# Final feed-forward block: PSUM banks dealt out again so that gate and up rotate over three banks each

A Trainium2 kernel in raw Bass, reviewed for correctness before it was run.

## The reference

~~~python
import numpy as np
import jax
import jax.numpy as jnp
def _softmax(x, axis=-1):
    return jax.nn.softmax(x, axis=axis)
def _gelu(x):
    return jax.nn.gelu(x, approximate=True)
def _silu(x):
    return jax.nn.silu(x)
def _sigmoid(x):
    return jax.nn.sigmoid(x)
def _layernorm(x, axis=-1, eps=1e-05):
    m = jnp.mean(x, axis=axis, keepdims=True)
    v = jnp.var(x, axis=axis, keepdims=True)
    return (x - m) / jnp.sqrt(v + eps)
def _scatter_add(tgt, idx, src, axis=0):
    return tgt.at[idx].add(src)
def _segment_sum(src, seg, n):
    return jax.ops.segment_sum(src, seg, n)
kernel_name = 'mk_perceiver_d1_seqx_r4_ead9d0'
def setup_inputs(seed: int=0):
    np.random.seed(seed)
    _w = jnp.asarray
    def _rec_inputs():
        import jax
        import jax.numpy as jnp
        _rk = jax.random.key(seed)
        x = -0.0003929 + 0.9999 * jax.random.normal(jax.random.fold_in(_rk, 1), (64, 32, 256), jnp.float32)
        _lenS = 32 - jax.random.randint(jax.random.fold_in(_rk, 7), (64,), 0, max(1, 32 // 4) + 1, jnp.int32)
        _lenS2 = 257 - jax.random.randint(jax.random.fold_in(_rk, 8), (64,), 0, max(1, 257 // 4) + 1, jnp.int32)
        _ctx_1024P = jax.random.normal(jax.random.fold_in(_rk, 11), (64, 16, 256), jnp.float32)
        _ctx_1024c = jax.random.dirichlet(jax.random.fold_in(_rk, 511), 0.3 * jnp.ones((16,), jnp.float32), (64, 257))
        _ctx_1024t = jnp.einsum('bsk,bkd->bsd', _ctx_1024c, _ctx_1024P)
        _ctx_1024t = _ctx_1024t * jax.lax.rsqrt(jnp.mean(jnp.square(_ctx_1024t)) + 1e-12) * 0.953939
        ctx_1024 = 2.81802e-05 + 1.00001 * (_ctx_1024t + 0.3 * jax.random.normal(jax.random.fold_in(_rk, 611), (64, 257, 256), jnp.float32))
        return (x, ctx_1024)
    x, ctx_1024 = _rec_inputs()
    def _L0_xattn_setup():
        import jax, jax.numpy as jnp
        import numpy as np
        B, SQ, SV, D = (8, 512, 512, 256)
        key = jax.random.key(seed)
        kq, kv = jax.random.split(key)
        query = jax.random.normal(kq, (B, SQ, D), dtype=jnp.float32)
        value = jax.random.normal(kv, (B, SV, D), dtype=jnp.float32)
        return {'query': query, 'value': value}
    _L0_xattn_all = _L0_xattn_setup()
    _L0_xattn_in = {k: v for k, v in _L0_xattn_all.items() if k in ()}
    del _L0_xattn_all
    def _L0_attn_setup():
        import jax, jax.numpy as jnp
        import numpy as np
        B, L, D, H, F = (2, 256, 256, 16, 1024)
        DH = D // H
        EPS = 1e-06
        def _layernorm(x, g, b, eps=1e-05):
            m = jnp.mean(x, axis=-1, keepdims=True)
            v = jnp.mean((x - m) ** 2, axis=-1, keepdims=True)
            return (x - m) / jnp.sqrt(v + eps) * g + b
        def _decoder_layer(inputs, Wq, bq, Wk, bk, Wv, bv, Wo, bo, ln1_g, ln1_b, W1, b1, W2, b2, ln2_g, ln2_b):
            Bn, Ln, Dn = inputs.shape
            def heads(W, b):
                return (inputs @ W + b).reshape(Bn, Ln, H, DH).transpose(0, 2, 1, 3)
            q = jax.nn.sigmoid(heads(Wq, bq))
            k = jax.nn.sigmoid(heads(Wk, bk))
            v = heads(Wv, bv)
            normal = (jnp.arange(Ln, dtype=jnp.float32) + 1.0)[None, None, :]
            sink_in = normal / jnp.einsum('bhld,bhld->bhl', q + EPS, jnp.cumsum(k, axis=2) + EPS)
            src_out = normal / jnp.einsum('bhld,bhld->bhl', k + EPS, jnp.cumsum(q, axis=2) + EPS)
            cons_sink = jnp.einsum('bhld,bhld->bhl', q + EPS, jnp.cumsum(k * src_out[..., None], axis=2) + EPS) / normal
            cons_src = jnp.einsum('bhld,bhld->bhl', k + EPS, jnp.cumsum(q * sink_in[..., None], axis=2) + EPS) / normal
            cons_src = jnp.clip(cons_src, -1.0, 1.0)
            sink_alloc = jax.nn.sigmoid(cons_sink)
            cons_src = jnp.exp(cons_src)
            src_comp = cons_src / jnp.cumsum(cons_src, axis=-1) * normal
            qs = q * (sink_in / normal)[..., None]
            vs = v * src_comp[..., None]
            kv = jnp.cumsum(jnp.einsum('bhld,bhlm->bhldm', k, vs), axis=2)
            x = jnp.einsum('bhld,bhldm->bhlm', qs, kv) * sink_alloc[..., None]
            x = x.transpose(0, 2, 1, 3).reshape(Bn, Ln, Dn)
            attn = x @ Wo + bo
            h = _layernorm(inputs + attn, ln1_g, ln1_b)
            ffn = jax.nn.gelu(h @ W1 + b1, approximate=False) @ W2 + b2
            return _layernorm(h + ffn, ln2_g, ln2_b)
        key = jax.random.key(seed)
        ks = jax.random.split(key, 12)
        def w(k, shape):
            return jax.random.normal(k, shape, dtype=jnp.float32) * 0.02
        return {'inputs': jax.random.normal(ks[0], (B, L, D), dtype=jnp.float32), 'attn_mask': jnp.zeros((L, L), dtype=jnp.bool_), 'Wq': w(ks[1], (D, D)), 'bq': jnp.zeros((D,), jnp.float32), 'Wk': w(ks[2], (D, D)), 'bk': jnp.zeros((D,), jnp.float32), 'Wv': w(ks[3], (D, D)), 'bv': jnp.zeros((D,), jnp.float32), 'Wo': w(ks[4], (D, D)), 'bo': jnp.zeros((D,), jnp.float32), 'ln1_g': jnp.ones((D,), jnp.float32), 'ln1_b': jnp.zeros((D,), jnp.float32), 'W1': w(ks[5], (D, F)), 'b1': jnp.zeros((F,), jnp.float32), 'W2': w(ks[6], (F, D)), 'b2': jnp.zeros((D,), jnp.float32), 'ln2_g': jnp.ones((D,), jnp.float32), 'ln2_b': jnp.zeros((D,), jnp.float32)}
    _L0_attn_all = _L0_attn_setup()
    _L0_attn_in = {k: v for k, v in _L0_attn_all.items() if k in ('attn_mask', 'Wq', 'bq', 'Wk', 'bk', 'Wv', 'bv', 'Wo', 'bo', 'ln1_g', 'ln1_b', 'W1', 'b1', 'W2', 'b2', 'ln2_g', 'ln2_b')}
    del _L0_attn_all
    def _L0_ffn_setup():
        import jax, jax.numpy as jnp
        import numpy as np
        QMAX = 127.0
        def _ste_round(v):
            return v + jax.lax.stop_gradient(jnp.round(v) - v)
        def _act_fake_quant(x, clip_factor):
            scale = jax.nn.sigmoid(clip_factor) * jnp.max(jnp.abs(x)) / QMAX
            return jnp.clip(_ste_round(x / scale), -QMAX - 1.0, QMAX) * scale
        def _weight_fake_quant(w):
            scale = jnp.max(jnp.abs(w), axis=1, keepdims=True) / QMAX
            return jnp.clip(_ste_round(w / scale), -QMAX - 1.0, QMAX) * scale
        key = jax.random.key(seed)
        k1, k2, k3, k4 = jax.random.split(key, 4)
        B, S, H, I = (8, 2048, 256, 704)
        return {'x': jax.random.normal(k1, (B, S, H), dtype=jnp.float32), 'clip_x': jnp.full((1,), 4.0, dtype=jnp.float32), 'clip_down': jnp.full((1,), 4.0, dtype=jnp.float32), 'w_gate': jax.random.normal(k2, (I, H), dtype=jnp.float32) * 0.02, 'w_up': jax.random.normal(k3, (I, H), dtype=jnp.float32) * 0.02, 'w_down': jax.random.normal(k4, (H, I), dtype=jnp.float32) * 0.02}
    _L0_ffn_all = _L0_ffn_setup()
    _L0_ffn_in = {k: v for k, v in _L0_ffn_all.items() if k in ('clip_x', 'clip_down', 'w_gate', 'w_up', 'w_down')}
    del _L0_ffn_all
    return {'x': x, 'ctx_1024': ctx_1024, 'L0_attn_attn_mask': _L0_attn_in['attn_mask'], 'L0_attn_Wq': _L0_attn_in['Wq'], 'L0_attn_bq': _L0_attn_in['bq'], 'L0_attn_Wk': _L0_attn_in['Wk'], 'L0_attn_bk': _L0_attn_in['bk'], 'L0_attn_Wv': _L0_attn_in['Wv'], 'L0_attn_bv': _L0_attn_in['bv'], 'L0_attn_Wo': _L0_attn_in['Wo'], 'L0_attn_bo': _L0_attn_in['bo'], 'L0_attn_ln1_g': _L0_attn_in['ln1_g'], 'L0_attn_ln1_b': _L0_attn_in['ln1_b'], 'L0_attn_W1': _L0_attn_in['W1'], 'L0_attn_b1': _L0_attn_in['b1'], 'L0_attn_W2': _L0_attn_in['W2'], 'L0_attn_b2': _L0_attn_in['b2'], 'L0_attn_ln2_g': _L0_attn_in['ln2_g'], 'L0_attn_ln2_b': _L0_attn_in['ln2_b'], 'L0_ffn_clip_x': _L0_ffn_in['clip_x'], 'L0_ffn_clip_down': _L0_ffn_in['clip_down'], 'L0_ffn_w_gate': _L0_ffn_in['w_gate'], 'L0_ffn_w_up': _L0_ffn_in['w_up'], 'L0_ffn_w_down': _L0_ffn_in['w_down']}
def reference(x, ctx_1024, L0_attn_attn_mask, L0_attn_Wq, L0_attn_bq, L0_attn_Wk, L0_attn_bk, L0_attn_Wv, L0_attn_bv, L0_attn_Wo, L0_attn_bo, L0_attn_ln1_g, L0_attn_ln1_b, L0_attn_W1, L0_attn_b1, L0_attn_W2, L0_attn_b2, L0_attn_ln2_g, L0_attn_ln2_b, L0_ffn_clip_x, L0_ffn_clip_down, L0_ffn_w_gate, L0_ffn_w_up, L0_ffn_w_down):
    import jax
    import jax.numpy as jnp
    def _L0_xattn_ref(query, value):
        import jax, jax.numpy as jnp
        import numpy as np
        B, SQ, SV, D = (8, 512, 512, 256)
        scores = jnp.einsum('bqd,bkd->bqk', query, value)
        distribution = jax.nn.softmax(scores, axis=-1)
        attention = jnp.einsum('bqk,bkd->bqd', distribution, value)
        return attention
    def _L0_attn_ref(inputs, attn_mask, Wq, bq, Wk, bk, Wv, bv, Wo, bo, ln1_g, ln1_b, W1, b1, W2, b2, ln2_g, ln2_b):
        import jax, jax.numpy as jnp
        import numpy as np
        B, L, D, H, F = (2, 256, 256, 16, 1024)
        DH = D // H
        EPS = 1e-06
        def _layernorm(x, g, b, eps=1e-05):
            m = jnp.mean(x, axis=-1, keepdims=True)
            v = jnp.mean((x - m) ** 2, axis=-1, keepdims=True)
            return (x - m) / jnp.sqrt(v + eps) * g + b
        def _decoder_layer(inputs, Wq, bq, Wk, bk, Wv, bv, Wo, bo, ln1_g, ln1_b, W1, b1, W2, b2, ln2_g, ln2_b):
            Bn, Ln, Dn = inputs.shape
            def heads(W, b):
                return (inputs @ W + b).reshape(Bn, Ln, H, DH).transpose(0, 2, 1, 3)
            q = jax.nn.sigmoid(heads(Wq, bq))
            k = jax.nn.sigmoid(heads(Wk, bk))
            v = heads(Wv, bv)
            normal = (jnp.arange(Ln, dtype=jnp.float32) + 1.0)[None, None, :]
            sink_in = normal / jnp.einsum('bhld,bhld->bhl', q + EPS, jnp.cumsum(k, axis=2) + EPS)
            src_out = normal / jnp.einsum('bhld,bhld->bhl', k + EPS, jnp.cumsum(q, axis=2) + EPS)
            cons_sink = jnp.einsum('bhld,bhld->bhl', q + EPS, jnp.cumsum(k * src_out[..., None], axis=2) + EPS) / normal
            cons_src = jnp.einsum('bhld,bhld->bhl', k + EPS, jnp.cumsum(q * sink_in[..., None], axis=2) + EPS) / normal
            cons_src = jnp.clip(cons_src, -1.0, 1.0)
            sink_alloc = jax.nn.sigmoid(cons_sink)
            cons_src = jnp.exp(cons_src)
            src_comp = cons_src / jnp.cumsum(cons_src, axis=-1) * normal
            qs = q * (sink_in / normal)[..., None]
            vs = v * src_comp[..., None]
            kv = jnp.cumsum(jnp.einsum('bhld,bhlm->bhldm', k, vs), axis=2)
            x = jnp.einsum('bhld,bhldm->bhlm', qs, kv) * sink_alloc[..., None]
            x = x.transpose(0, 2, 1, 3).reshape(Bn, Ln, Dn)
            attn = x @ Wo + bo
            h = _layernorm(inputs + attn, ln1_g, ln1_b)
            ffn = jax.nn.gelu(h @ W1 + b1, approximate=False) @ W2 + b2
            return _layernorm(h + ffn, ln2_g, ln2_b)
        return _decoder_layer(inputs, Wq, bq, Wk, bk, Wv, bv, Wo, bo, ln1_g, ln1_b, W1, b1, W2, b2, ln2_g, ln2_b)
    def _L0_ffn_ref(x, clip_x, clip_down, w_gate, w_up, w_down):
        import jax, jax.numpy as jnp
        import numpy as np
        QMAX = 127.0
        def _ste_round(v):
            return v + jax.lax.stop_gradient(jnp.round(v) - v)
        def _act_fake_quant(x, clip_factor):
            scale = jax.nn.sigmoid(clip_factor) * jnp.max(jnp.abs(x)) / QMAX
            return jnp.clip(_ste_round(x / scale), -QMAX - 1.0, QMAX) * scale
        def _weight_fake_quant(w):
            scale = jnp.max(jnp.abs(w), axis=1, keepdims=True) / QMAX
            return jnp.clip(_ste_round(w / scale), -QMAX - 1.0, QMAX) * scale
        xq = _act_fake_quant(x, clip_x[0])
        gate = jnp.einsum('bsh,ih->bsi', xq, _weight_fake_quant(w_gate))
        up = jnp.einsum('bsh,ih->bsi', xq, _weight_fake_quant(w_up))
        h = _act_fake_quant(jax.nn.silu(gate) * up, clip_down[0])
        return jnp.einsum('bsi,hi->bsh', h, _weight_fake_quant(w_down))
    x = x + _L0_xattn_ref(_layernorm(x, axis=-1), ctx_1024)
    x = x + _L0_attn_ref(_layernorm(x, axis=-1), L0_attn_attn_mask, L0_attn_Wq, L0_attn_bq, L0_attn_Wk, L0_attn_bk, L0_attn_Wv, L0_attn_bv, L0_attn_Wo, L0_attn_bo, L0_attn_ln1_g, L0_attn_ln1_b, L0_attn_W1, L0_attn_b1, L0_attn_W2, L0_attn_b2, L0_attn_ln2_g, L0_attn_ln2_b)
    x = x + _L0_ffn_ref(_layernorm(x, axis=-1), L0_ffn_clip_x, L0_ffn_clip_down, L0_ffn_w_gate, L0_ffn_w_up, L0_ffn_w_down)
    return x
_drawn_inputs = setup_inputs
def setup_inputs(seed=0):
    import zlib
    import numpy as np
    out = dict(_drawn_inputs(seed))
    spreads = {'L0_attn_bq': (0.0, 0.8),
     'L0_attn_bk': (0.0, 0.8),
     'L0_attn_bv': (0.0, 0.8),
     'L0_attn_bo': (0.0, 0.1),
     'L0_attn_ln1_g': (1.0, 0.2),
     'L0_attn_ln1_b': (0.0, 0.1),
     'L0_attn_b1': (0.0, 0.616),
     'L0_attn_b2': (0.0, 0.1),
     'L0_attn_ln2_g': (1.0, 0.2),
     'L0_attn_ln2_b': (0.0, 0.1)}
    factors = {'L0_attn_Wq': 8.0,
     'L0_attn_Wk': 8.0,
     'L0_attn_Wv': 4.264,
     'L0_attn_Wo': 3.443,
     'L0_ffn_w_gate': 5.14,
     'L0_ffn_w_up': 4.87,
     'L0_ffn_w_down': 4.832}
    for name, (base, spread) in spreads.items():
        noise = np.random.default_rng([zlib.crc32(name.encode()), seed]).standard_normal(out[name].shape)
        drawn = base * np.exp(spread * noise) if base else spread * noise
        out[name] = jnp.asarray(drawn.astype(out[name].dtype))
    for name, factor in factors.items():
        out[name] = (out[name] * factor).astype(out[name].dtype)
    return out
~~~

## The kernel before

This version passed the check below.

Parts that the change does not touch are left out, as marked.

~~~python
from contextlib import ExitStack
import numpy as np
import concourse.bass as bass
from concourse import mybir
F32 = mybir.dt.float32
BF16 = mybir.dt.bfloat16
ALU = mybir.AluOpType
ACT = mybir.ActivationFunctionType
AX = mybir.AxisListType
P = 128
B, LQ, D = 64, 32, 256
S = 257
H, DH = 16, 16
F = 1024
I = 704
BG = P // LQ
G = B // BG
DK = D // P
KT = (S - 1) // P
FT = F // P
IT = -(-I // P)
IP = IT * P
IL = I - (IT - 1) * P
GC = 4
C = G // GC
TC = GC * P
EPS_LN, EPS_FLOW = 1e-5, 1e-6
QMAX = 127.0
ARENA = 17000
MAGIC = 1.5 * 2.0 ** 23
ROWS = ["bq", "bk", "bv", "bo", "b2", "ln1_g", "ln1_b", "ln2_g", "ln2_b"]
def program(nc, x, ctx_kv, wqkv, wo, rows, b1, w1, w2, clips, wg, wu, wd, consts, out):
    es = ExitStack()
    with es:
        def sb(name, shape, dt=F32):
            return es.enter_context(nc.sbuf_tensor(name, shape, dt))
        def sem(name):
            return es.enter_context(nc.semaphore(name))
        bank = [es.enter_context(nc.psum_tensor(f"bank{i}", [P, 512], F32)) for i in range(8)]
# ... lines 40 to 62 left out
        h_all = sb("h_all", [P, G, D])
        work = sb("work", [P, 2 * FT * TC])
        gT = work[:, FT * TC:].rearrange("p (f t) -> p f t", f=FT)
        wgT = sb("wgT", [P, DK, IP], BF16)
        wuT = sb("wuT", [P, DK, IP], BF16)
        wdT = sb("wdT", [P, IT, D], BF16)
        stat = sb("stat", [P, GC, 6])
        mv = sb("mv", [P, GC, 2])
# ... lines 71 to 104 left out
        def each(g, n=1):
            return bass.ds(g * n, n)
        passed = sem("passed")
        consts_in, tails_in, weights_in = sem("consts_in"), sem("tails_in"), sem("weights_in")
# ... lines 109 to 113 left out
        NKV = 4
        B_DVE, BY_ACT = 1, (0, 2, 3)
        XF = 4
# ... lines 117 to 129 left out
        B_S, B_P, B_A = 4, 5, 6
        kv_first_in = [sem(f"kv_first_in{s}") for s in range(NKV)]
        kv_in = [sem(f"kv_in{s}") for s in range(NKV)]
        KV_DMAS = 1 + BG
# ... lines 134 to 144 left out
        def rsqrt_var(pool, g, s, mv_made, ve_made, mean_out, mean_made, rstd_out, rstd_made):
            done(pool, mv_made, g)
            pool.sem_inc(passed, 1)
            nc.gpsimd.tensor_scalar(ve[:, s:s + 1], mv[:, s, 1:2], EPS_LN, None, ALU.add).then_inc(ve_made, 1)
            nc.gpsimd.tensor_copy(mean_out[:, each(g)], mv[:, s, 0:1]).then_inc(mean_made, 1)
            done(pool, ve_made, g)
# ... lines 151 to 162 left out
        with nc.Block() as block:
            @block.sync
            def _(sp):
                def load(g, s):
# ... lines 167 to 170 left out
                    for b in range(BG):
                        sp.dma_start(tail[s][b * LQ:(b + 1) * LQ, :],
                                     ctx_kv[each(g * BG + b), S - 1, :].to_broadcast([LQ, D])).then_inc(kv_in[s], 16)
                sp.dma_start(cst[:], consts).then_inc(consts_in, 16)
                sp.dma_start(x_all[:, 0:XF, :], x_tok[:, 0:XF, :]).then_inc(x_first_in, 16)
# ... lines 176 to 417 left out
            HT = P // DH
            HA = 6
# ... lines 420 to 451 left out
            B_QK, B_SUM, B_HEADS, B_V, B_K, B_Q, B_X, B_WO = range(8)
            by_head = "p (h d) -> p h d"
            def spread_heads(ap, n):
                return ap.unsqueeze(2).to_broadcast([P, n, DH])
            def block_of(b):
                return slice(b * LQ, (b + 1) * LQ)
# ... lines 458 to 460 left out
            h_new = a.take(GC * D).rearrange("p (g d) -> p g d", g=GC)
            hT = a.take(DK * TC).rearrange("p (k t) -> p k t", k=DK)
            h_end = a.at
            h_raw_made, h_gain_made, h_made, h_kept, h_turned = (
                sem(n) for n in ("h_raw_made", "h_gain_made", "h_made", "h_kept", "h_turned"))
            def spread_groups(ap):
                return ap.unsqueeze(1).to_broadcast([P, GC, D])
            def h_norm(dve, g):
                done(dve, r_rstd, g + GC - 1)
# ... lines 470 to 601 left out
            def _(act):
# ... lines 603 to 623 left out
                def part_heads(g, s):
                    done(act, q_turned, g)
                    past(act, heads_made, g, 1)
                    for h in range(HA):
                        nc.scalar.mul(q_heads[:, :, h, :], bank[B_Q][:, 0:D].rearrange("p (k t) -> p k t", k=DK),
                                      head_of[:, h:h + 1]).then_inc(q_heads_by_act, 1)
                def place(g, s):
# ... lines 631 to 664 left out
            def _(pool):
# ... lines 666 to 668 left out
                def add_eps(g, s):
                    done(pool, qk_made, g)
                    past(pool, terms2_made, g, 2)
                    nc.gpsimd.tensor_tensor(qk_eps[s], qk[s], eps_flow[:, 0:1].to_broadcast([P, 2 * D]),
                                            ALU.add).then_inc(qk_eps_made, 1)
                def rsqrt_r(g, s):
                    rsqrt_var(pool, g, s, r_mv, r_ve, meanr_of, r_mean, rstdr_of, r_rstd)
                def scale_v(g, s):
# ... lines 677 to 680 left out
                    for e in range(2):
                        nc.gpsimd.tensor_tensor(to[:, :, 3 * DH * e:3 * DH * e + DH],
                                                vv[s].rearrange("p (m e d) -> p m e d", e=2, d=DH)[:, :, e, :],
                                                comp.rearrange("p (m e) -> p m e", e=2)[:, :, e:e + 1].to_broadcast([P, H // 2, DH]),
                                                ALU.mult).then_inc(vs_made, 1)
                def step(g, s):
# ... lines 687 to 704 left out
            def _(dve):
# ... lines 706 to 741 left out
                def part_heads(g, s):
                    done(dve, q_turned, g)
                    past(dve, heads_made, g, 1)
                    for h in range(HA, HT):
                        nc.vector.tensor_scalar(q_heads[:, :, h, :], bank[B_V][:, 0:D].rearrange("p (k t) -> p k t", k=DK),
                                                head_of[:, h:h + 1], None, ALU.mult).then_inc(q_heads_by_dve, 1)
                def sum_inverse(g, s):
                    done(dve, src_summed, g)
# ... lines 750 to 755 left out
                def mask(g, s):
                    done(dve, heads_made, g)
                    past(dve, placed_by_act, g, 1, 2)
                    nc.vector.tensor_tensor(qk_blocks, bank[B_HEADS][:].rearrange("p (h t) -> p h t", h=H),
                                            causal_block.unsqueeze(1).to_broadcast([P, H, LQ]), ALU.mult).then_inc(masked, 1)
                def place(g, s, b):
                    done(dve, masked, g)
# ... lines 763 to 845 left out
            wd_q = a.take(DK * IP // 2).bitcast(BF16).rearrange("p (k i) -> p k i", k=DK)
            turned_weights = [t[:, k, :] for t in (wgT, wuT) for k in range(DK)] + \
                [wdT[:, 4 * n:min(4 * n + 4, IT), :].rearrange("p t d -> p (t d)") for n in range(-(-IT // 4))]
            gu_in, wd_in = sem("gu_in"), sem("wd_in")
            hT_made = sem("hT_made")
# ... lines 851 to 858 left out
            ymax = sb("ymax", [P, G])
            wscale = sb("wscale", [P, 2 * IT + DK])
            def under_way(g, stage):
                return not isinstance(g, int) or 0 <= g - stage < G
            def chunk(c):
                return bass.ds(c * GC, GC)
            @block.sync
            def _(sp):
# ... lines 867 to 873 left out
            def _(pe):
                def turn_h(c):
                    done(pe, h_made, c, GC)
                    past(pe, hT_made, c, 1, DK)
                    for k in range(DK):
                        for j in range(GC):
                            m = pe.transpose(bank[2 + k][:, j * P:(j + 1) * P], h_new[:, j, k * P:(k + 1) * P], ident)
                        m.then_inc(h_turned, GC // DK)
                def up(c):
                    done(pe, hT_made, c, DK)
                    for f in range(FT):
# ... lines 885 to 914 left out
                        for j, block_in in enumerate(of_bank):
                            m = pe.transpose(bank[6 + n % 2][:].bitcast(BF16)[:, j * P:(j + 1) * P], block_in, ident_b[:])
                        m.then_inc(w_turned, 1)
                def step(c, s):
                    up(c)
                    if isinstance(c, int) and c == C - 1:
                        turn_weights()
                    down(c, (0, 1))
                    if exists(c, 1, C):
                        turn_h(c + 1)
                    down(c, (2, 3))
                turn_h(0)
                pe.wait_ge(ffn_in, 16 * FFN_WEIGHTS)
                steps(pe, step, C, 1, 1, 1)
            @block.scalar
            def _(act):
                def copy_hT(c):
                    for k in range(DK):
                        act.wait_ge(h_turned, GC * c + GC // DK * (k + 1))
                        nc.scalar.copy(hT[:, k, :], bank[2 + k][:]).then_inc(hT_made, 1)
                def step(c, s):
                    for f in range(FT):
                        act.wait_ge(up_made, FT * c + f + 1)
                        if f == 0:
                            past(act, down_made, c, 1, GC)
                        nc.scalar.activation(gT[:, f, :], bank[f % 2][:], ACT.Gelu, bias=b1_sb[:, f:f + 1]).then_inc(gelu_made, 1)
                    if exists(c, 1, C):
                        copy_hT(c + 1)
                copy_hT(0)
                act.wait_ge(ffn_in, 16 * FFN_WEIGHTS)
                steps(act, step, C, 1, 1, 1)
            @block.gpsimd
            def _(pool):
                def h_part(g):
                    h_times_gain(pool, g)
                    h_keep(g)
                def h_keep(g):
                    done(pool, h_made, g + GC - 1)
                    nc.gpsimd.tensor_tensor(h_all[:, bass.ds(g, GC), :], h_new, spread_groups(row_of["b2"]),
                                            ALU.add).then_inc(h_kept, GC)
                    here = x_all[:, bass.ds(g, GC), :]
                    nc.gpsimd.tensor_tensor(here, here, spread_groups(row_of["ln2_b"]), ALU.add).then_inc(shifted, GC)
                def root(g, s, mv_made, mvs, ves, ve_made, rs, rs_made):
                    done(pool, mv_made, g)
                    pool.sem_inc(passed, 1)
                    nc.gpsimd.tensor_scalar(ves[:, s:s + 1], mvs[:, s, 1:2], EPS_LN, None, ALU.add).then_inc(ve_made, 1)
                    done(pool, ve_made, g)
                    nc.gpsimd.tensor_tensor(rs[:, s:s + 1], ves[:, s:s + 1], minus_half[:, 0:1], ALU.pow).then_inc(rs_made, 1)
                def gain(g, s):
                    done(pool, f_raw_made, g)
                    nc.gpsimd.tensor_tensor(f_gain[:, s, :], f_raw[:, s, :], row_of["ln2_g"], ALU.mult).then_inc(f_gain_made, 1)
                def step(g, s):
                    if under_way(g, 1):
                        gain(g - 1, (s - 1) % GC)
                    if under_way(g, 0):
                        root(g, s, f_mv_made, f_mv, f_ve, f_ve_made, f_rs, f_rstd)
                    if under_way(g, 2):
                        root(g - 2, (s - 2) % GC, x2_mv_made, x2_mv, x2_ve, x2_ve_made, x2_rs, x2_rstd)
                    if s == GC - 1 and exists(g, GC + 1):
                        h_part(g + GC + 1)
                h_keep(0)
                h_part(GC)
                steps(pool, step, G, GC, GC, 2 * GC)
                for g in range(G, G + 3):
                    step(g, g % GC)
            @block.vector
            def _(dve):
                def h_part(g):
                    h_norm(dve, g)
                    h_plus_bias(dve, g)
                def add_h(g, s):
                    done(dve, down_made, g)
                    done(dve, h_kept, g)
                    nc.vector.tensor_tensor(f_new[:, s, :], bank[4 + s % 2][:, 0:D], h_all[:, g, :], ALU.add).then_inc(f_made, 1)
                def norm_f(g, s):
                    done(dve, f_rstd, g)
                    nc.vector.tensor_scalar(f_raw[:, s, :], f_new[:, s, :], f_mv[:, s, 0:1], f_rs[:, s:s + 1],
                                            ALU.subtract, ALU.mult).then_inc(f_raw_made, 1)
                def stats(g, s, made, src, dst, stats_made):
                    done(dve, made, g)
                    dve.sem_inc(passed, 1)
                    nc.vector.bn_stats(dst[:, s, :], src).then_inc(stats_made, 1)
                def moments(g, s, stats_made, src, dst, mv_made):
                    done(dve, stats_made, g)
                    dve.sem_inc(passed, 1)
                    nc.vector.bn_aggr(dst[:, s, :], src[:, s, :]).then_inc(mv_made, 1)
                def add_x(g, s):
                    done(dve, shifted, g)
                    done(dve, f_gain_made, g)
                    nc.vector.tensor_tensor(x_all[:, g, :], f_gain[:, s, :], x_all[:, g, :], ALU.add).then_inc(x2_made, 1)
                def norm_x(g, s):
                    done(dve, x2_rstd, g)
                    nc.vector.tensor_scalar(h_all[:, g, :], x_all[:, g, :], x2_mv[:, s, 0:1],
                                            x2_rs[:, s:s + 1], ALU.subtract, ALU.mult).then_inc(y3_made, 1)
                def max_y(g, s):
                    done(dve, y3_made, g)
                    nc.vector.tensor_reduce(ymax[:, each(g)], h_all[:, g, :], AX.X, ALU.max,
                                            apply_absolute_value=True)
                def round_weights():
                    for t in (wg_raw, wu_raw):
                        nc.vector.memset(t[IL:P, IT - 1, :], 0.0).then_inc(w_padded, 1)
                    dve.wait_ge(gu_in, 16 * 4)
                    dve.wait_ge(wd_in, 16)
                    dve.wait_ge(w_padded, 2)
                    raws = ((wg_raw, 0, IT), (wu_raw, IT, IT), (wd_raw, 2 * IT, DK))
                    for t, at, n in raws:
                        nc.vector.tensor_reduce(wmax[:, at:at + n], t, AX.X, ALU.max,
                                                apply_absolute_value=True).then_inc(wmax_made, 1)
                    dve.wait_ge(wmax_made, 3)
                    nc.vector.tensor_scalar(wscale[:], wmax, 1.0 / QMAX, None, ALU.mult).then_inc(wscale_made, 1)
                    dve.wait_ge(wscale_made, 1)
                    nc.vector.reciprocal(winv, wscale[:]).then_inc(winv_made, 1)
                    dve.wait_ge(winv_made, 1)
                    for n in range(2):
                        nc.vector.memset(winv[IL:P, (n + 1) * IT - 1:(n + 1) * IT], 0.0).then_inc(winv_made, 1)
                    dve.wait_ge(winv_made, 3)
                    for t, at, n in raws:
                        for j in range(n):
                            nc.vector.tensor_scalar(t[:, j, :], t[:, j, :], winv[:, at + j:at + j + 1], QMAX,
                                                    ALU.mult, ALU.min).then_inc(w_scaled, 1)
                    dve.wait_ge(w_scaled, 2 * IT + DK)
                    for t, at, n in raws:
                        nc.vector.tensor_scalar(t, t, -QMAX - 1.0, MAGIC, ALU.max, ALU.add).then_inc(w_rounded, 1)
                    dve.wait_ge(w_rounded, 3)
                    nc.vector.memset(wd_q[:, :, I:IP], 0.0).then_inc(w_quantised, 1)
                    for q, t in ((wg_q, wg_raw), (wu_q, wu_raw), (wd_q[:, :, 0:I], wd_raw)):
                        nc.vector.tensor_scalar(q, t, -MAGIC, None, ALU.add).then_inc(w_quantised, 1)
                def copy_weights():
                    for n, dst in enumerate(turned_weights):
                        dve.wait_ge(w_turned, n + 1)
                        nc.vector.tensor_copy(dst, bank[6 + n % 2][:].bitcast(BF16)[:, 0:dst.free_size()]).then_inc(w_copied, 1)
                def step(g, s):
                    s1, s2, s3 = ((s - n) % GC for n in (1, 2, 3))
                    if under_way(g, 0):
                        add_h(g, s)
                    if under_way(g, 1):
                        norm_f(g - 1, s1)
                    if under_way(g, 0):
                        stats(g, s, f_made, f_new[:, s, :], f_stat, f_stats)
                    if under_way(g, 2):
                        add_x(g - 2, s2)
                    if under_way(g, 0):
                        moments(g, s, f_stats, f_stat, f_mv, f_mv_made)
                    if under_way(g, 3):
                        norm_x(g - 3, s3)
                    if under_way(g, 2):
                        stats(g - 2, s2, x2_made, x_all[:, g - 2, :], x2_stat, x2_stats)
                    if under_way(g, 3):
                        max_y(g - 3, s3)
                    if under_way(g, 2):
                        moments(g - 2, s2, x2_stats, x2_stat, x2_mv, x2_mv_made)
                    if s == GC - 1 and exists(g, GC + 1):
                        h_part(g + GC + 1)
                    if isinstance(g, int) and g == G - GC - 1:
                        copy_weights()
                h_part(GC)
                round_weights()
                steps(dve, step, G, GC, GC, 2 * GC)
                for g in range(G, G + 3):
                    step(g, g % GC)
        GU = 2
        U, TU = G // GU, GU * P
        a = Arena(arena)
        hid = a.take(IT * G * P).rearrange("p (t n) -> p t n", t=IT)
        xq = [a.take(GC * D // 2).bitcast(BF16).rearrange("p (g d) -> p g d", g=GC) for _ in range(2)]
        xqT = a.take(DK * G * P // 2).bitcast(BF16).rearrange("p (k t) -> p k t", k=DK)
        w = Arena(work, IT * G * P // 2)
        gate = [w.take(TC) for _ in range(3)]
        up = w.take(TC)
        hq = work[:, 0:IT * G * P // 2].bitcast(BF16).rearrange("p (t n) -> p t n", t=IT)
        out_scale = r_all[:, 0, :]
        scaled = [r_all[:, 1 + n, :] for n in range(4)]
        hmax = sb("hmax", [P, IT * C])
        xmax_row, xmax_all, scale_x, inv_x, hmax_row, hmax_all, scale_h, inv_h = (
            sb(n, [P, 1]) for n in ("xmax_row", "xmax_all", "scale_x", "inv_x", "hmax_row", "hmax_all", "scale_h", "inv_h"))
        scale_gu = sb("scale_gu", [P, 2 * IT])
        xmax_made, xmax_spread, scale_x_made, inv_x_made, scale_gu_made = (
            sem(n) for n in ("xmax_made", "xmax_spread", "scale_x_made", "inv_x_made", "scale_gu_made"))
        x_cut, x_rounded, xq_made, xq_turned, xqT_made = (
            sem(n) for n in ("x_cut", "x_rounded", "xq_made", "xq_turned", "xqT_made"))
        gate_up_made, gate_made, up_copied, hid_by_dve, hid_by_pool, hmax_made = (
            sem(n) for n in ("gate_up_made", "gate_made", "up_copied", "hid_by_dve", "hid_by_pool", "hmax_made"))
        hmax_row_made, hmax_spread, scale_h_made, inv_h_made, wd_spread, out_scale_made = (
            sem(n) for n in ("hmax_row_made", "hmax_spread", "scale_h_made", "inv_h_made", "wd_spread", "out_scale_made"))
        h_cut, h_rounded, hq_made, h_down, down_scaled, result_made, result_out = (
            sem(n) for n in ("h_cut", "h_rounded", "hq_made", "h_down", "down_scaled", "result_made", "result_out"))
        POOL_TILES = (0, 3)
        def of_pool(n):
            return n % IT in POOL_TILES
        def made(eng, n):
            eng.wait_ge(hid_by_pool if of_pool(n) else hid_by_dve, sum(of_pool(m) == of_pool(n) for m in range(n + 1)))
        out_tok = out.rearrange("(u g b) l d -> u (b l) g d", b=BG, g=GU)
        with nc.Block() as block:
            @block.sync
            def _(sp):
                def store(u, s):
                    done(sp, result_made, u, GU)
                    sp.dma_start(out_tok[u], x_all[:, bass.ds(u * GU, GU), :]).then_inc(result_out, 16)
                steps(sp, store, U, 2, 0, 0)
                sp.wait_ge(result_out, 16 * U)
            @block.tensor
            def _(pe):
                def turn(c, s):
                    done(pe, xq_made, c)
                    past(pe, xqT_made, c, 2)
                    for k in range(DK):
                        for j in range(GC):
                            m = pe.transpose(bank[s][:].bitcast(BF16)[:, (k * GC + j) * P:(k * GC + j + 1) * P],
                                             xq[s][:, j, k * P:(k + 1) * P], ident_b[:])
                    m.then_inc(xq_turned, 1)
                def gate_up(c, s):
                    done(pe, xqT_made, c)
                    for t in range(IT):
                        n = IT * c + t - 2
                        if n >= 0:
                            pe.wait_ge(gate_made, n + 1)
                            if of_pool(n):
                                pe.wait_ge(up_copied, sum(map(of_pool, range(n + 1))))
                            else:
                                made(pe, n)
                        for b, w in ((2, wgT), (4, wuT)):
                            for k in range(DK):
                                m = pe.matmul(bank[b + t % 2][:], w[:, k, t * P:(t + 1) * P], xqT[:, k, bass.ds(c * TC, TC)],
                                              start=(k == 0), stop=(k == DK - 1))
                        m.then_inc(gate_up_made, 1)
                def step(c, s):
                    gate_up(c, s)
                    if exists(c, 1, C):
                        turn(c + 1, 1 - s)
                def down(u, s):
                    done(pe, hq_made, u)
                    for j in range(GU):
                        past(pe, down_scaled, u, 2, GU)
                        for t in range(IT):
                            m = pe.matmul(bank[GU * s + j][:, 0:D], hq[:, t, bass.ds(u * TU + j * P, P)], wdT[:, t, :],
                                          start=(t == 0), stop=(t == IT - 1))
                        m.then_inc(h_down, 1)
                for k in range(DK):
                    m = pe.matmul(bank[7][:, k * P:(k + 1) * P], wscale[:, 2 * IT + k:2 * IT + k + 1].to_broadcast([P, P]),
                                  ident, start=(k == 0), stop=(k == DK - 1), skip_group_check=True)
                m.then_inc(wd_spread, 1)
                turn(0, 0)
                for c in range(C):
                    step(c, c % 2)
                steps(pe, down, U, 2, 2, 0)
            @block.scalar
            def _(act):
                def cut(c, s):
                    done(act, x_rounded, c)
                    past(act, xq_turned, c, 2)
                    nc.scalar.add(xq[s], h_all[:, chunk(c), :], -MAGIC).then_inc(x_cut, 1)
                def copy_xqT(c, s):
                    done(act, xq_turned, c)
                    nc.scalar.copy(xqT[:, :, bass.ds(c * TC, TC)],
                                   bank[s][:].bitcast(BF16).rearrange("p (k t) -> p k t", k=DK)).then_inc(xqT_made, 1)
                def step(c, s):
                    if exists(c, 1, C):
                        cut(c + 1, 1 - s)
                    for t in range(IT):
                        n = IT * c + t
                        act.wait_ge(gate_up_made, n + 1)
                        if n >= 3:
                            made(act, n - 3)
                        nc.scalar.activation(gate[n % 3], bank[2 + t % 2][:], ACT.Silu,
                                             scale=scale_gu[:, t:t + 1]).then_inc(gate_made, 1)
                        if of_pool(n):
                            if n >= IT:
                                made(act, max(m for m in range(n) if of_pool(m)))
                            nc.scalar.mul(up, bank[4 + t % 2][:], scale_gu[:, IT + t:IT + t + 1]).then_inc(up_copied, 1)
                    if exists(c, 1, C):
                        copy_xqT(c + 1, 1 - s)
                def cut_h(u, s):
                    done(act, h_rounded, u)
                    nc.scalar.add(hq[:, :, bass.ds(u * TU, TU)], hid[:, :, bass.ds(u * TU, TU)], -MAGIC).then_inc(h_cut, 1)
                cut(0, 0)
                act.wait_ge(scale_gu_made, 1)
                copy_xqT(0, 0)
                for c in range(C):
                    step(c, c % 2)
                steps(act, cut_h, U, 2, 0, 0)
            @block.gpsimd
            def _(pool):
                pool.wait_ge(xmax_made, 1)
                nc.gpsimd.partition_all_reduce(xmax_all[:], xmax_row[:], P, bass.bass_isa.ReduceOp.max).then_inc(xmax_spread, 1)
                for i, n in enumerate(filter(of_pool, range(IT * C))):
                    pool.wait_ge(up_copied, i + 1)
                    pool.wait_ge(gate_made, n + 1)
                    c, t = divmod(n, IT)
                    nc.gpsimd.tensor_tensor(hid[:, t, c * TC:(c + 1) * TC], gate[n % 3], up, ALU.mult).then_inc(hid_by_pool, 1)
                pool.wait_ge(hmax_row_made, 1)
                nc.gpsimd.partition_all_reduce(hmax_all[:], hmax_row[:], P, bass.bass_isa.ReduceOp.max).then_inc(hmax_spread, 1)
                def result(g, s):
                    done(pool, down_scaled, g)
                    nc.gpsimd.tensor_tensor(x_all[:, g, :], scaled[s], x_all[:, g, :], ALU.add).then_inc(result_made, 1)
                steps(pool, result, G, 4, 0, 0)
            @block.vector
            def _(dve):
                def scales(row_max, all_max, spread, clip, scale, scale_made, inv, inv_made):
                    dve.wait_ge(spread, 1)
                    nc.vector.tensor_scalar(scale[:], all_max[:], clip_sig[:, clip:clip + 1], 1.0 / QMAX, ALU.mult,
                                            ALU.mult).then_inc(scale_made, 1)
                    dve.wait_ge(scale_made, 1)
                    nc.vector.reciprocal(inv[:], scale[:]).then_inc(inv_made, 1)
                    dve.wait_ge(inv_made, 1)
                def round_x(c, s):
                    nc.vector.tensor_scalar(h_all[:, chunk(c), :], h_all[:, chunk(c), :], inv_x[:], MAGIC,
                                            ALU.mult, ALU.add).then_inc(x_rounded, 1)
                def clip_x(c, s):
                    done(dve, x_cut, c)
                    nc.vector.tensor_scalar(xq[s], xq[s], QMAX, -QMAX - 1.0, ALU.min, ALU.max).then_inc(xq_made, 1)
                def max_of(n):
                    made(dve, n)
                    c, t = divmod(n, IT)
                    nc.vector.tensor_reduce(hmax[:, n:n + 1], hid[:, t, c * TC:(c + 1) * TC], AX.X, ALU.max,
                                            apply_absolute_value=True).then_inc(hmax_made, 1)
                def step(c, s):
                    if exists(c, 2, C):
                        round_x(c + 2, s)
                    for t in range(IT):
                        if t == IT // 2 and exists(c, 1, C):
                            clip_x(c + 1, 1 - s)
                        n = IT * c + t
                        if not of_pool(n):
                            dve.wait_ge(gate_made, n + 1)
                            nc.vector.scalar_tensor_tensor(out=hid[:, t, c * TC:(c + 1) * TC], in0=bank[4 + t % 2][:],
                                                           scalar=scale_gu[:, IT + t:IT + t + 1], in1=gate[n % 3],
                                                           op0=ALU.mult, op1=ALU.mult).then_inc(hid_by_dve, 1)
                        for m in (n - 1, n - 3):
                            if m >= 0 and of_pool(m) == (m == n - 3):
                                max_of(m)
                def scale_down(u, s):
                    for j in range(GU):
                        dve.wait_ge(h_down, GU * u + j + 1)
                        past(dve, result_made, u, 2, GU)
                        nc.vector.tensor_tensor(scaled[GU * s + j], bank[GU * s + j][:, 0:D], out_scale,
                                                ALU.mult).then_inc(down_scaled, 1)
                def round_h(u, s):
                    here = hid[:, :, bass.ds(u * TU, TU)]
                    nc.vector.tensor_scalar(here, here, inv_h[:], MAGIC, ALU.mult, ALU.add).then_inc(h_rounded, 1)
                def clip_h(u, s):
                    done(dve, h_cut, u)
                    here = hq[:, :, bass.ds(u * TU, TU)]
                    nc.vector.tensor_scalar(here, here, QMAX, -QMAX - 1.0, ALU.min, ALU.max).then_inc(hq_made, 1)
                nc.vector.tensor_reduce(xmax_row[:], ymax[:], AX.X, ALU.max).then_inc(xmax_made, 1)
                scales(xmax_row, xmax_all, xmax_spread, 0, scale_x, scale_x_made, inv_x, inv_x_made)
                round_x(0, 0)
                round_x(1, 1)
                nc.vector.tensor_scalar(scale_gu[:], wscale[:, 0:2 * IT], scale_x[:], None, ALU.mult).then_inc(scale_gu_made, 1)
                clip_x(0, 0)
                dve.wait_ge(scale_gu_made, 1)
                for c in range(C):
                    step(c, c % 2)
                for m in range(IT * C - 3, IT * C):
                    if of_pool(m) or m == IT * C - 1:
                        max_of(m)
                dve.wait_ge(hmax_made, IT * C)
                nc.vector.tensor_reduce(hmax_row[:], hmax[:], AX.X, ALU.max).then_inc(hmax_row_made, 1)
                scales(hmax_row, hmax_all, hmax_spread, 1, scale_h, scale_h_made, inv_h, inv_h_made)
                round_h(0, 0)
                dve.wait_ge(wd_spread, 1)
                nc.vector.tensor_scalar(out_scale, bank[7][:, 0:D], scale_h[:], None, ALU.mult).then_inc(out_scale_made, 1)
                round_h(1, 1)
                clip_h(0, 0)
                dve.wait_ge(out_scale_made, 1)
                def step_down(u, s):
                    if exists(u, 2, U):
                        round_h(u + 2, s)
                    if exists(u, 1, U):
                        clip_h(u + 1, 1 - s)
                    scale_down(u, s)
                steps(dve, step_down, U, 2, 2, 2)
def kernel(**inputs):
    import numpy as _np
    import concourse.bacc as _bacc
    from concourse.bass_utils import run_bass_kernel_spmd as _run
    def of(name):
        return _np.ascontiguousarray(_np.asarray(inputs[name]))
    def attn(*names):
        return [of("L0_attn_" + n) for n in names]
    j = _np.arange(P)
    causal = (j[:, None] // LQ == j[None, :] // LQ) & (j[:, None] <= j[None, :])
    head = j[:, None] // DH == _np.arange(P // DH)[None, :]
    place = (j % LQ + 1).astype(_np.float32)
    consts = _np.concatenate([_np.eye(P), causal, head, place[:, None], 1 / place[:, None],
                              -place[:, None], -1 / place[:, None],
                              _np.broadcast_to((j % LQ == 0)[:, None] & (j < 3 * LQ)[:, None], (P, P)),
                              j[:, None] % LQ <= _np.arange(LQ)[None, :]],
                             axis=1).astype(_np.float32)
    arrays = {
        "x": of("x"), "ctx_kv": of("ctx_1024"),
        "wqkv": _np.concatenate(attn("Wq", "Wk", "Wv"), axis=1), "wo": of("L0_attn_Wo"),
        "rows": _np.concatenate(attn("bq", "bk", "bv", "bo", "b2", "ln1_g", "ln1_b", "ln2_g", "ln2_b")),
        "b1": _np.ascontiguousarray(of("L0_attn_b1").reshape(FT, P).T),
        "w1": of("L0_attn_W1"), "w2": of("L0_attn_W2"),
        "clips": _np.concatenate([of("L0_ffn_clip_x"), of("L0_ffn_clip_down")]),
        "wg": of("L0_ffn_w_gate"), "wu": of("L0_ffn_w_up"), "wd": of("L0_ffn_w_down"),
        "consts": consts,
    }
    nc = _bacc.Bacc("TRN2", target_bir_lowering=False, num_devices=1)
    args = {n: nc.dram_tensor(n, a.shape, mybir.dt.from_np(a.dtype), kind="ExternalInput").ap() for n, a in arrays.items()}
    args["out"] = nc.dram_tensor("out", (B, LQ, D), F32, kind="ExternalOutput").ap()
    program(nc, **args)
    r = _run(nc, [arrays], core_ids=[0])
    return r.results[0]["out"]
~~~

## The change

The gate and up products of the quantised feed-forward get three PSUM banks each in place of two, so that TensorE can run three tiles ahead of the engines that drain them. To free bank 7, the transposes of the quantised input keep one bank in place of two, and the spread of the down-projection scales moves to bank 1. The down projection moves to banks 2 to 5, and the waits on bank reuse are shifted to the new distances.

~~~diff
--- before.py
+++ after.py
@@ -1098,8 +1098,9 @@
             sem(n) for n in ("hmax_row_made", "hmax_spread", "scale_h_made", "inv_h_made", "wd_spread", "out_scale_made"))
         h_cut, h_rounded, hq_made, h_down, down_scaled, result_made, result_out = (
             sem(n) for n in ("h_cut", "h_rounded", "hq_made", "h_down", "down_scaled", "result_made", "result_out"))
         POOL_TILES = (0, 3)
+        B_GATE, B_UP = [bank[b] for b in (2, 3, 6)], [bank[b] for b in (4, 5, 7)]
         def of_pool(n):
             return n % IT in POOL_TILES
         def made(eng, n):
             eng.wait_ge(hid_by_pool if of_pool(n) else hid_by_dve, sum(of_pool(m) == of_pool(n) for m in range(n + 1)))
@@ -1115,27 +1116,27 @@
             @block.tensor
             def _(pe):
                 def turn(c, s):
                     done(pe, xq_made, c)
-                    past(pe, xqT_made, c, 2)
+                    past(pe, xqT_made, c, 1)
                     for k in range(DK):
                         for j in range(GC):
-                            m = pe.transpose(bank[s][:].bitcast(BF16)[:, (k * GC + j) * P:(k * GC + j + 1) * P],
+                            m = pe.transpose(bank[0][:].bitcast(BF16)[:, (k * GC + j) * P:(k * GC + j + 1) * P],
                                              xq[s][:, j, k * P:(k + 1) * P], ident_b[:])
                     m.then_inc(xq_turned, 1)
                 def gate_up(c, s):
                     done(pe, xqT_made, c)
                     for t in range(IT):
-                        n = IT * c + t - 2
-                        if n >= 0:
-                            pe.wait_ge(gate_made, n + 1)
-                            if of_pool(n):
-                                pe.wait_ge(up_copied, sum(map(of_pool, range(n + 1))))
+                        n = IT * c + t
+                        if n >= 3:
+                            pe.wait_ge(gate_made, n - 2)
+                            if of_pool(n - 3):
+                                pe.wait_ge(up_copied, sum(map(of_pool, range(n - 2))))
                             else:
-                                made(pe, n)
-                        for b, w in ((2, wgT), (4, wuT)):
+                                made(pe, n - 3)
+                        for b, w in ((B_GATE, wgT), (B_UP, wuT)):
                             for k in range(DK):
-                                m = pe.matmul(bank[b + t % 2][:], w[:, k, t * P:(t + 1) * P], xqT[:, k, bass.ds(c * TC, TC)],
+                                m = pe.matmul(b[n % 3][:], w[:, k, t * P:(t + 1) * P], xqT[:, k, bass.ds(c * TC, TC)],
                                               start=(k == 0), stop=(k == DK - 1))
                         m.then_inc(gate_up_made, 1)
                 def step(c, s):
                     gate_up(c, s)
@@ -1145,13 +1146,13 @@
                     done(pe, hq_made, u)
                     for j in range(GU):
                         past(pe, down_scaled, u, 2, GU)
                         for t in range(IT):
-                            m = pe.matmul(bank[GU * s + j][:, 0:D], hq[:, t, bass.ds(u * TU + j * P, P)], wdT[:, t, :],
+                            m = pe.matmul(bank[2 + GU * s + j][:, 0:D], hq[:, t, bass.ds(u * TU + j * P, P)], wdT[:, t, :],
                                           start=(t == 0), stop=(t == IT - 1))
                         m.then_inc(h_down, 1)
                 for k in range(DK):
-                    m = pe.matmul(bank[7][:, k * P:(k + 1) * P], wscale[:, 2 * IT + k:2 * IT + k + 1].to_broadcast([P, P]),
+                    m = pe.matmul(bank[1][:, k * P:(k + 1) * P], wscale[:, 2 * IT + k:2 * IT + k + 1].to_broadcast([P, P]),
                                   ident, start=(k == 0), stop=(k == DK - 1), skip_group_check=True)
                 m.then_inc(wd_spread, 1)
                 turn(0, 0)
                 for c in range(C):
@@ -1165,23 +1166,23 @@
                     nc.scalar.add(xq[s], h_all[:, chunk(c), :], -MAGIC).then_inc(x_cut, 1)
                 def copy_xqT(c, s):
                     done(act, xq_turned, c)
                     nc.scalar.copy(xqT[:, :, bass.ds(c * TC, TC)],
-                                   bank[s][:].bitcast(BF16).rearrange("p (k t) -> p k t", k=DK)).then_inc(xqT_made, 1)
+                                   bank[0][:].bitcast(BF16).rearrange("p (k t) -> p k t", k=DK)).then_inc(xqT_made, 1)
                 def step(c, s):
                     if exists(c, 1, C):
                         cut(c + 1, 1 - s)
                     for t in range(IT):
                         n = IT * c + t
                         act.wait_ge(gate_up_made, n + 1)
                         if n >= 3:
                             made(act, n - 3)
-                        nc.scalar.activation(gate[n % 3], bank[2 + t % 2][:], ACT.Silu,
+                        nc.scalar.activation(gate[n % 3], B_GATE[n % 3][:], ACT.Silu,
                                              scale=scale_gu[:, t:t + 1]).then_inc(gate_made, 1)
                         if of_pool(n):
                             if n >= IT:
                                 made(act, max(m for m in range(n) if of_pool(m)))
-                            nc.scalar.mul(up, bank[4 + t % 2][:], scale_gu[:, IT + t:IT + t + 1]).then_inc(up_copied, 1)
+                            nc.scalar.mul(up, B_UP[n % 3][:], scale_gu[:, IT + t:IT + t + 1]).then_inc(up_copied, 1)
                     if exists(c, 1, C):
                         copy_xqT(c + 1, 1 - s)
                 def cut_h(u, s):
                     done(act, h_rounded, u)
@@ -1235,9 +1236,9 @@
                             clip_x(c + 1, 1 - s)
                         n = IT * c + t
                         if not of_pool(n):
                             dve.wait_ge(gate_made, n + 1)
-                            nc.vector.scalar_tensor_tensor(out=hid[:, t, c * TC:(c + 1) * TC], in0=bank[4 + t % 2][:],
+                            nc.vector.scalar_tensor_tensor(out=hid[:, t, c * TC:(c + 1) * TC], in0=B_UP[n % 3][:],
                                                            scalar=scale_gu[:, IT + t:IT + t + 1], in1=gate[n % 3],
                                                            op0=ALU.mult, op1=ALU.mult).then_inc(hid_by_dve, 1)
                         for m in (n - 1, n - 3):
                             if m >= 0 and of_pool(m) == (m == n - 3):
@@ -1245,9 +1246,9 @@
                 def scale_down(u, s):
                     for j in range(GU):
                         dve.wait_ge(h_down, GU * u + j + 1)
                         past(dve, result_made, u, 2, GU)
-                        nc.vector.tensor_tensor(scaled[GU * s + j], bank[GU * s + j][:, 0:D], out_scale,
+                        nc.vector.tensor_tensor(scaled[GU * s + j], bank[2 + GU * s + j][:, 0:D], out_scale,
                                                 ALU.mult).then_inc(down_scaled, 1)
                 def round_h(u, s):
                     here = hid[:, :, bass.ds(u * TU, TU)]
                     nc.vector.tensor_scalar(here, here, inv_h[:], MAGIC, ALU.mult, ALU.add).then_inc(h_rounded, 1)
@@ -1271,9 +1272,9 @@
                 nc.vector.tensor_reduce(hmax_row[:], hmax[:], AX.X, ALU.max).then_inc(hmax_row_made, 1)
                 scales(hmax_row, hmax_all, hmax_spread, 1, scale_h, scale_h_made, inv_h, inv_h_made)
                 round_h(0, 0)
                 dve.wait_ge(wd_spread, 1)
-                nc.vector.tensor_scalar(out_scale, bank[7][:, 0:D], scale_h[:], None, ALU.mult).then_inc(out_scale_made, 1)
+                nc.vector.tensor_scalar(out_scale, bank[1][:, 0:D], scale_h[:], None, ALU.mult).then_inc(out_scale_made, 1)
                 round_h(1, 1)
                 clip_h(0, 0)
                 dve.wait_ge(out_scale_made, 1)
                 def step_down(u, s):
~~~

## The check

The check is the build for the chip, then a run in the instruction-level simulator with its race detector on. The run must end, and the outputs must be finite and agree with the reference within bounds. The ways it can end:

A. it passes
B. a data race: two accesses to the same memory (SBUF, PSUM or DRAM) that nothing orders, a PSUM bank conflict among them
C. a semaphore race: a wait that different increments can meet, or an increment or clear that is not ordered with a wait and can change what the wait sees
D. deadlock or hang: instructions wait on each other for ever, whether the build finds the cycle, the simulator stops, or the run times out
E. NaN or inf turns up in an output or on the way
F. wrong values: finite, but they differ from the reference by more than the check allows
G. a read of memory that was never written or still holds another tile's data, or an access out of bounds
H. the build refuses the kernel: no space, an operand or instruction that the hardware rules do not allow, or a check of the builder such as low-precision accumulation
I. the chip stops the program with an error

## The review, before the run

The definitions of `done` and `past` are not shown. Their meaning is read from uses in the version that passed: `past(e, s, c, k)` waits until trip c-k has finished and does nothing when c < k.

**New bank map.** Bank 0 holds transposes and bank 1 the scale spread. Gate uses 2, 3, 6 and up uses 4, 5, 7. Down uses 2 to 5. Every reader was changed with its writer: `B_GATE[n % 3]` in the Silu, `B_UP[n % 3]` in `scalar.mul` and `scalar_tensor_tensor`, `bank[0]` in `copy_xqT`, `bank[1]` in `out_scale`, and `bank[2 + GU * s + j]` in both `down` and `scale_down`. No old index remains in this block.

**Gate banks.** Tile n overwrites the bank of tile n-3. ScalarE reads that bank and then raises `gate_made` to n-2. TensorE waits `pe.wait_ge(gate_made, n - 2)`, which is exact. At n = 3 it waits for 1, which is tile 0.

**Up banks.** Pool tiles are n % 6 in (0, 3), so they always fall on bank 4, which ScalarE drains. The wait counts pool tiles in `range(n - 2)`, that is 0 to n-3: at n = 3 it is 1, at n = 6 it is 2. Other tiles fall on banks 5 and 7, which VectorE drains, and `made(pe, n - 3)` counts `hid_by_dve` through n-3. At n = 4 it waits for 1 (tile 1) and at n = 5 for 2. Each of these semaphores has a single incrementing engine, in program order.

**Readers of up.** VectorE waits `gate_made` at n+1, and ScalarE raised that only after `gate_up_made` reached n+1. That increment sits on the last up matmul. TensorE running one tile further ahead breaks nothing in SBUF. `gate[n % 3]` and `up` are guarded by ScalarE's own `made(act, n - 3)`, which also covers `up` at n = 3.

**Bank 0, now single.** `turn(c+1)` follows `gate_up(c)`, which already waited for `copy_xqT(c)` through `done(pe, xqT_made, c)`. The new `past(pe, xqT_made, c, 1)` asks for the same value, so it can neither race nor add a cycle. `turn(0, 0)` needs no wait. Eight 128-column bf16 blocks fill 2 KiB exactly.

**Bank 1.** The two spread matmuls open with `start` only at k = 0. The second relies on the first having cleared the written bits of the whole bank. The Trainium skill's PSUM page gives the zero region as the full 2 KiB bank on the quadrants written, so columns 128 to 255 are overwritten although earlier gelu-input matmuls left their bits set. This is the place that deserves the least trust, because bank 7 previously held bf16 transposes. Nothing else writes bank 1 in this block, and VectorE waits `wd_spread`. The earlier Gelu reads of bank 1 end before the previous block's last down products.

**Down on 2 to 5.** `down(0)` waits for `hq_made`. That follows `h_cut`, `h_rounded`, the scale, `hmax_row`, and `hmax_made` at 24. Each maximum waits for its `hid` tile, which follows its gate read and its up read. The last reads are n = 21 (bank 4, ScalarE), 22 (bank 5, VectorE) and 23 (bank 7, VectorE), and all lie in that chain. Reuse after two trips is held by `past(pe, down_scaled, u, 2, GU)`: s = 0 uses 2 and 3, s = 1 uses 4 and 5.

**Banks 6 and 7 from the block before.** VectorE's `copy_weights` reads them. The first new write is at n = 2, after `xqT_made`, which depends on `xq_made` from later VectorE work.

**Deadlock.** The gate and up waits are looser than before (n-3 against n-2), and the tightened `past` is already met. `clip_x(c+1)` at t = 3 needs only tiles that TensorE has been allowed to issue.

**Numerics and build.** The same operations run on the same operands. IT = 6 is a multiple of 3, so the rotation stays aligned across chunks. No memory or semaphores were added.

Chances: A 93%, B 2.5%, C 0.5%, D 1%, E 0.3%, F 1.7%, G 0.4%, H 0.5%, I 0.1%.

Forecast: A

## The result

The version passed the check.

## Which parts matter

Each of these was run through the same check:

- the change without its part at lines 1119 to 1137 (from `past(pe, xqT_made, c, 2)`) of the kernel before: read memory that it had not written, or went out of bounds ("RuntimeError: Attempt to read data for psum tensor bank7 (id: 8) accessed memory that's partially uninitialized")
- the change without its part at lines 1183 to 1239 (from `nc.scalar.mul(up, bank[4 + t % 2][:], scale_gu[:, IT + t:IT + t + 1]).`) of the kernel before: failed with a data race ("PsumBankConflict: PSUM bank conflict (core 0): DVE READ(bank4) and the earlier PE WRITE(bank4) both use PSUM bank 4, partitions 0-31, and nothing orders them: the earlier instruction is PE instruction #1584 and engine DVE is only synchronized with PE instructions through #1580. Two engines may not access one 2048-byte PSUM bank within the same 32-partition quadrant at the same time, reads included and whether or not their bytes overlap (here partitions 0-127 on PE and 0-127 on DVE): the bank is one single-ported RAM per partition and the hardware does no")

## Why

**Gate and up banks, writer against reader.** TensorE now writes tile n to `b[n % 3][:]`. The Silu reads `B_GATE[n % 3][:]`, and the two readers of up read `B_UP[n % 3][:]`. The runs with a part left out show that the two sides must move together.

With the TensorE part left out, the writer keeps `t % 2` and the readers rotate over three. Tiles 0 and 1 still agree: banks 2 and 4, then 3 and 5. At tile 2 the writer goes back to banks 2 and 4, while ScalarE reads bank 6 and VectorE reads bank 7.

The run stopped on `bank7`, "partially uninitialized". The printed lines fit that. The weight transposes bring at most 768 bf16 columns to bank 7, which is 1,536 of 2,048 bytes. Transpose n = 4 brings 1,024 to bank 6, so all of bank 6 had been written and a stale read there would raise no such error.

With the up readers left out, TensorE rotates and the readers keep `bank[4 + t % 2][:]`. At tile 2 VectorE would read bank 4, though tile 2's up product went to bank 7. Tile 3 is written to bank 4, and its waits cover tile 0 only. Nothing orders the two, and the run reported an unordered `DVE READ(bank4)` and `PE WRITE(bank4)`. The same pairing recurs at t = 2 of every chunk. The instruction numbers are not tied to a trip here.

**Reuse distance.** Tile n overwrites the banks of tile n-3. `pe.wait_ge(gate_made, n - 2)` is met once ScalarE has read the gate of tile n-3. The up bank is held by `sum(map(of_pool, range(n - 2)))` on `up_copied` for tiles 0 and 3 of a chunk, and by `made(pe, n - 3)` for the rest. At n = 3, 4 and 5 these wait for one copy, one VectorE tile and two VectorE tiles. Any of these three set one lower would let TensorE overwrite an up bank still being read (not run). The gate wait has slack of its own, since each of these up waits already lies behind the Silu of tile n-3.

**Bank 0.** One bank now holds the transposes of every chunk. `turn(c + 1)` follows `gate_up(c)` in TensorE's order. That call opens with `done(pe, xqT_made, c)`, and so waits for the last read of bank 0. By this reading the tightened `past(pe, xqT_made, c, 1)` asks for nothing new. No run separates it from the rest of its part.

**Bank 1.** Only the k = 0 matmul of the scale spread sets `start`; k = 1 fills the other 128 columns. Gelu inputs were accumulated in bank 1 earlier. The Trainium skill's PSUM page says a first matmul clears the written bits of the whole 2 KiB bank on the quadrants it writes, so k = 1 overwrites rather than adds. Passing agrees with this. `wd_spread` orders VectorE's read.

**Banks 2 to 5 for down.** `down` and `scale_down` both use `bank[2 + GU * s + j]`. The first down product waits for `hq_made`. That lies behind `dve.wait_ge(hmax_made, IT * C)`, and so behind the last reads of the gate and up banks. Moving only one side would pair a product with the wrong bank (not run).

**Not settled.** No run shown leaves out the moves of bank 1 or of the down banks by themselves. The definitions of `done` and `past`, and parts of the block before, are not printed. Whether the third bank saves time is not shown.

## On a chip

Nothing shown is a run on a chip. The Trainium skill's PSUM page says that two engines on one bank and quadrant at once raise an error and that a mistake with the written bits gives wrong numbers without one, so the waits on bank reuse and the `start` of the bank 1 spread are the lines a chip run would still have to confirm. Any gain in speed from three banks is also open.

## The review in hindsight

The forecast was right. The deciding step was pairing each writer with each reader under the new map ("Every reader was changed with its writer") and then working the reuse waits out with numbers at n = 3, 4, 5 and 6. Both runs with a part left out failed exactly where that pairing was undone: a read of bank 7, which had been filled only in part and by no up product, and an unordered read and write of bank 4.

The observation that bank 0's new `past` "asks for the same value" as an earlier wait also stands, from the order of `gate_up` and `turn`.

One step is loose. The deadlock paragraph says `clip_x(c+1)` "needs only tiles that TensorE has been allowed to issue". In the code `clip_x` waits on `x_cut`, which ScalarE raises at the head of its step, after `x_rounded` and, through `past`, `xq_turned`. Following that chain would have closed the point properly; the conclusion does not change.

Naming bank 1 as the place of least trust was reasonable, but no run shown tests it alone.

## What to carry to other kernels

When a rotation over PSUM banks changes length, list every writer and reader of each bank and compute the index on both sides for the first few tiles. A mismatch can stay hidden until the first tile where the two formulas part, here tile 2. Then recount each reuse wait for the new distance, engine by engine, because tiles of one rotation may be drained by different engines. A bank left fully written by earlier work can hide a stale read that a partly written bank exposes.
